# Query-projection prologue: transposed tokens kept as two half buffers, projections spread between transposes, first context split moved earlier

A Trainium2 kernel in raw Bass, reviewed for correctness before it was run.

## The reference

~~~python
import numpy as np
import jax
import jax.numpy as jnp
def _softmax(x, axis=-1):
    return jax.nn.softmax(x, axis=axis)
def _gelu(x):
    return jax.nn.gelu(x, approximate=True)
def _silu(x):
    return jax.nn.silu(x)
def _sigmoid(x):
    return jax.nn.sigmoid(x)
def _layernorm(x, axis=-1, eps=1e-05):
    m = jnp.mean(x, axis=axis, keepdims=True)
    v = jnp.var(x, axis=axis, keepdims=True)
    return (x - m) / jnp.sqrt(v + eps)
def _scatter_add(tgt, idx, src, axis=0):
    return tgt.at[idx].add(src)
def _segment_sum(src, seg, n):
    return jax.ops.segment_sum(src, seg, n)
kernel_name = 'mk_perceiver_d1_seqx_r2_05b1f0'
def setup_inputs(seed: int=0):
    np.random.seed(seed)
    _w = jnp.asarray
    def _rec_inputs():
        import jax
        import jax.numpy as jnp
        _rk = jax.random.key(seed)
        x = -0.0002928 + 1 * jax.random.normal(jax.random.fold_in(_rk, 1), (32, 32, 512), jnp.float32)
        _lenS = 32 - jax.random.randint(jax.random.fold_in(_rk, 7), (32,), 0, max(1, 32 // 4) + 1, jnp.int32)
        _lenS2 = 257 - jax.random.randint(jax.random.fold_in(_rk, 8), (32,), 0, max(1, 257 // 4) + 1, jnp.int32)
        _ctx_1024P = jax.random.normal(jax.random.fold_in(_rk, 11), (32, 16, 512), jnp.float32)
        _ctx_1024c = jax.random.dirichlet(jax.random.fold_in(_rk, 511), 0.3 * jnp.ones((16,), jnp.float32), (32, 257))
        _ctx_1024t = jnp.einsum('bsk,bkd->bsd', _ctx_1024c, _ctx_1024P)
        _ctx_1024t = _ctx_1024t * jax.lax.rsqrt(jnp.mean(jnp.square(_ctx_1024t)) + 1e-12) * 0.953939
        ctx_1024 = -1.39393e-06 + 0.999914 * (_ctx_1024t + 0.3 * jax.random.normal(jax.random.fold_in(_rk, 611), (32, 257, 512), jnp.float32))
        _validS = jnp.arange(32)[None, :] < _lenS[:, None]
        _validS2 = jnp.arange(257)[None, :] < _lenS2[:, None]
        _causal = jnp.tril(jnp.ones((32, 32), dtype=bool))
        mask_1x1xSxS2_ik0 = jnp.where(jnp.broadcast_to(_validS2[0:1, None, None, :], (1, 1, 32, 257)), 0, 1).astype(jnp.int32)
        return (x, ctx_1024, mask_1x1xSxS2_ik0)
    x, ctx_1024, mask_1x1xSxS2_ik0 = _rec_inputs()
    def _L0_xattn_setup():
        import jax, jax.numpy as jnp
        import numpy as np
        import math
        D_MODEL = 512
        N_HEADS = 16
        D_K = D_MODEL // N_HEADS
        B, S = (2, 1024)
        key = jax.random.key(seed)
        ks = jax.random.split(key, 11)
        sc = 1.0 / math.sqrt(D_MODEL)
        inp = {'q': jax.random.normal(ks[0], (B, S, D_MODEL), jnp.float32), 'k': jax.random.normal(ks[1], (B, S, D_MODEL), jnp.float32), 'v': jax.random.normal(ks[2], (B, S, D_MODEL), jnp.float32), 'mask': jnp.tril(jnp.ones((S, S), jnp.int32))[None, None], 'W_q': jax.random.normal(ks[3], (D_MODEL, D_MODEL), jnp.float32) * sc, 'b_q': jnp.zeros((D_MODEL,), jnp.float32), 'W_k': jax.random.normal(ks[4], (D_MODEL, D_MODEL), jnp.float32) * sc, 'b_k': jnp.zeros((D_MODEL,), jnp.float32), 'W_v': jax.random.normal(ks[5], (D_MODEL, D_MODEL), jnp.float32) * sc, 'b_v': jnp.zeros((D_MODEL,), jnp.float32), 'W_o': jax.random.normal(ks[6], (D_MODEL, D_MODEL), jnp.float32) * sc, 'b_o': jnp.zeros((D_MODEL,), jnp.float32)}
        return inp
    _L0_xattn_all = _L0_xattn_setup()
    _L0_xattn_in = {k: v for k, v in _L0_xattn_all.items() if k in ('W_q', 'b_q', 'W_k', 'b_k', 'W_v', 'b_v', 'W_o', 'b_o')}
    del _L0_xattn_all
    def _L0_attn_setup():
        import jax, jax.numpy as jnp
        import numpy as np
        D_MODEL = 512
        NUM_HEADS = 16
        HEAD_DIM = D_MODEL // NUM_HEADS
        LN_EPS = 0.001
        key = jax.random.key(seed)
        ks = jax.random.split(key, 10)
        B, T = (2, 1024)
        s = 1.0 / np.sqrt(D_MODEL)
        return {'x': jax.random.normal(ks[0], (B, T, D_MODEL), dtype=jnp.float32), 'Wq': jax.random.normal(ks[1], (D_MODEL, D_MODEL), dtype=jnp.float32) * s, 'Wk': jax.random.normal(ks[2], (D_MODEL, D_MODEL), dtype=jnp.float32) * s, 'Wv': jax.random.normal(ks[3], (D_MODEL, D_MODEL), dtype=jnp.float32) * s, 'Wg': jax.random.normal(ks[4], (D_MODEL, D_MODEL), dtype=jnp.float32) * s, 'bg': jnp.zeros((D_MODEL,), dtype=jnp.float32), 'Wo': jax.random.normal(ks[5], (D_MODEL, D_MODEL), dtype=jnp.float32) * s, 'bo': jnp.zeros((D_MODEL,), dtype=jnp.float32), 'ln_gamma': jnp.ones((D_MODEL,), dtype=jnp.float32), 'ln_beta': jnp.zeros((D_MODEL,), dtype=jnp.float32)}
    _L0_attn_all = _L0_attn_setup()
    _L0_attn_in = {k: v for k, v in _L0_attn_all.items() if k in ('Wq', 'Wk', 'Wv', 'Wg', 'bg', 'Wo', 'bo', 'ln_gamma', 'ln_beta')}
    del _L0_attn_all
    def _L0_ffn_setup():
        import jax, jax.numpy as jnp
        import numpy as np
        QB = 127.0
        EPS = 1e-05
        def _ste(x, q):
            return x + jax.lax.stop_gradient(q - x)
        def bitlinear(x, W, b):
            w_scale = jnp.clip(jnp.mean(jnp.abs(W)), EPS, None)
            Wq = _ste(W, jnp.clip(jnp.round(W / w_scale), -1.0, 1.0) * w_scale)
            x_scale = jnp.clip(jnp.max(jnp.abs(x), axis=-1, keepdims=True), EPS, None)
            xq = _ste(x, jnp.clip(jnp.round(x * (QB / x_scale)), -QB - 1.0, QB) * (x_scale / QB))
            return jnp.einsum('bnd,hd->bnh', xq, Wq) + b
        key = jax.random.key(seed)
        k0, k1, k2 = jax.random.split(key, 3)
        B, N, D = (8, 2048, 512)
        H = int(D * 4.0)
        x = jax.random.normal(k0, (B, N, D), dtype=jnp.float32)
        W1 = jax.random.normal(k1, (H, D), dtype=jnp.float32) * 0.02
        b1 = jnp.zeros((H,), dtype=jnp.float32)
        W2 = jax.random.normal(k2, (D, H), dtype=jnp.float32) * 0.02
        b2 = jnp.zeros((D,), dtype=jnp.float32)
        return {'x': x, 'W1': W1, 'b1': b1, 'W2': W2, 'b2': b2}
    _L0_ffn_all = _L0_ffn_setup()
    _L0_ffn_in = {k: v for k, v in _L0_ffn_all.items() if k in ('W1', 'b1', 'W2', 'b2')}
    del _L0_ffn_all
    return {'x': x, 'ctx_1024': ctx_1024, 'mask_1x1xSxS2_ik0': mask_1x1xSxS2_ik0, 'L0_xattn_W_q': _L0_xattn_in['W_q'], 'L0_xattn_b_q': _L0_xattn_in['b_q'], 'L0_xattn_W_k': _L0_xattn_in['W_k'], 'L0_xattn_b_k': _L0_xattn_in['b_k'], 'L0_xattn_W_v': _L0_xattn_in['W_v'], 'L0_xattn_b_v': _L0_xattn_in['b_v'], 'L0_xattn_W_o': _L0_xattn_in['W_o'], 'L0_xattn_b_o': _L0_xattn_in['b_o'], 'L0_attn_Wq': _L0_attn_in['Wq'], 'L0_attn_Wk': _L0_attn_in['Wk'], 'L0_attn_Wv': _L0_attn_in['Wv'], 'L0_attn_Wg': _L0_attn_in['Wg'], 'L0_attn_bg': _L0_attn_in['bg'], 'L0_attn_Wo': _L0_attn_in['Wo'], 'L0_attn_bo': _L0_attn_in['bo'], 'L0_attn_ln_gamma': _L0_attn_in['ln_gamma'], 'L0_attn_ln_beta': _L0_attn_in['ln_beta'], 'L0_ffn_W1': _L0_ffn_in['W1'], 'L0_ffn_b1': _L0_ffn_in['b1'], 'L0_ffn_W2': _L0_ffn_in['W2'], 'L0_ffn_b2': _L0_ffn_in['b2']}
def reference(x, ctx_1024, mask_1x1xSxS2_ik0, L0_xattn_W_q, L0_xattn_b_q, L0_xattn_W_k, L0_xattn_b_k, L0_xattn_W_v, L0_xattn_b_v, L0_xattn_W_o, L0_xattn_b_o, L0_attn_Wq, L0_attn_Wk, L0_attn_Wv, L0_attn_Wg, L0_attn_bg, L0_attn_Wo, L0_attn_bo, L0_attn_ln_gamma, L0_attn_ln_beta, L0_ffn_W1, L0_ffn_b1, L0_ffn_W2, L0_ffn_b2):
    import jax
    import jax.numpy as jnp
    def _L0_xattn_ref(q, k, v, mask, W_q, b_q, W_k, b_k, W_v, b_v, W_o, b_o):
        import jax, jax.numpy as jnp
        import numpy as np
        import math
        D_MODEL = 512
        N_HEADS = 16
        D_K = D_MODEL // N_HEADS
        B, S = (2, 1024)
        def split_heads(x):
            b, s, _ = x.shape
            return x.reshape(b, s, N_HEADS, D_K).transpose(0, 2, 1, 3)
        Q = split_heads(q @ W_q + b_q)
        K = split_heads(k @ W_k + b_k)
        V = split_heads(v @ W_v + b_v)
        scores = jnp.einsum('bhqd,bhkd->bhqk', Q, K) / math.sqrt(D_K)
        scores = jnp.where(mask == 0, jnp.float32(-1000000000.0), scores)
        attn = jax.nn.softmax(scores, axis=-1)
        out = jnp.einsum('bhqk,bhkd->bhqd', attn, V)
        out = out.transpose(0, 2, 1, 3).reshape(q.shape[0], -1, D_MODEL)
        return out @ W_o + b_o
    def _L0_attn_ref(x, Wq, Wk, Wv, Wg, bg, Wo, bo, ln_gamma, ln_beta):
        import jax, jax.numpy as jnp
        import numpy as np
        D_MODEL = 512
        NUM_HEADS = 16
        HEAD_DIM = D_MODEL // NUM_HEADS
        LN_EPS = 0.001
        B, T, D = x.shape
        H, dh = (NUM_HEADS, HEAD_DIM)
        def split_heads(z):
            return z.reshape(B, T, H, dh).transpose(0, 2, 1, 3)
        Q = split_heads(x @ Wq)
        K = split_heads(x @ Wk)
        V = split_heads(x @ Wv)
        G = jax.nn.swish(x @ Wg + bg)
        idx = jnp.arange(T, dtype=jnp.float32)
        diff = idx[:, None] - idx[None, :]
        causal = (diff >= 0).astype(jnp.float32)
        gammas = 1.0 - 2.0 ** (-5.0 - jnp.arange(H, dtype=jnp.float32))
        Dmask = gammas[:, None, None] ** jnp.maximum(diff, 0.0) * causal
        scale = float(dh) ** 0.5
        scores = jnp.einsum('bhtd,bhsd->bhts', Q, K) / scale
        ret = jnp.einsum('bhts,bhsd->bhtd', scores * Dmask[None], V)
        ret = ret.transpose(0, 2, 1, 3).reshape(B, T, D)
        mu = jnp.mean(ret, axis=-1, keepdims=True)
        var = jnp.mean(jnp.square(ret - mu), axis=-1, keepdims=True)
        ln = (ret - mu) / jnp.sqrt(var + LN_EPS) * ln_gamma + ln_beta
        return ln * G @ Wo + bo
    def _L0_ffn_ref(x, W1, b1, W2, b2):
        import jax, jax.numpy as jnp
        import numpy as np
        QB = 127.0
        EPS = 1e-05
        def _ste(x, q):
            return x + jax.lax.stop_gradient(q - x)
        def bitlinear(x, W, b):
            w_scale = jnp.clip(jnp.mean(jnp.abs(W)), EPS, None)
            Wq = _ste(W, jnp.clip(jnp.round(W / w_scale), -1.0, 1.0) * w_scale)
            x_scale = jnp.clip(jnp.max(jnp.abs(x), axis=-1, keepdims=True), EPS, None)
            xq = _ste(x, jnp.clip(jnp.round(x * (QB / x_scale)), -QB - 1.0, QB) * (x_scale / QB))
            return jnp.einsum('bnd,hd->bnh', xq, Wq) + b
        h = bitlinear(x, W1, b1)
        h = jax.nn.gelu(h, approximate=False)
        return bitlinear(h, W2, b2)
    x = x + _L0_xattn_ref(_layernorm(x, axis=-1), ctx_1024, ctx_1024, mask_1x1xSxS2_ik0, L0_xattn_W_q, L0_xattn_b_q, L0_xattn_W_k, L0_xattn_b_k, L0_xattn_W_v, L0_xattn_b_v, L0_xattn_W_o, L0_xattn_b_o)
    x = x + _L0_attn_ref(_layernorm(x, axis=-1), L0_attn_Wq, L0_attn_Wk, L0_attn_Wv, L0_attn_Wg, L0_attn_bg, L0_attn_Wo, L0_attn_bo, L0_attn_ln_gamma, L0_attn_ln_beta)
    x = x + _L0_ffn_ref(_layernorm(x, axis=-1), L0_ffn_W1, L0_ffn_b1, L0_ffn_W2, L0_ffn_b2)
    return x
_drawn_inputs = setup_inputs
def setup_inputs(seed=0):
    import zlib
    import numpy as np
    out = dict(_drawn_inputs(seed))
    spreads = {'L0_xattn_b_q': (0.0, 0.1),
     'L0_xattn_b_k': (0.0, 0.8),
     'L0_xattn_b_v': (0.0, 0.1),
     'L0_xattn_b_o': (0.0, 0.1),
     'L0_attn_bg': (0.0, 0.1),
     'L0_attn_bo': (0.0, 0.1),
     'L0_attn_ln_gamma': (1.0, 0.2),
     'L0_attn_ln_beta': (0.0, 0.1),
     'L0_ffn_b1': (0.0, 0.324),
     'L0_ffn_b2': (0.0, 0.1)}
    factors = {}
    for name, (base, spread) in spreads.items():
        noise = np.random.default_rng([zlib.crc32(name.encode()), seed]).standard_normal(out[name].shape)
        drawn = base * np.exp(spread * noise) if base else spread * noise
        out[name] = jnp.asarray(drawn.astype(out[name].dtype))
    for name, factor in factors.items():
        out[name] = (out[name] * factor).astype(out[name].dtype)
    return out
~~~

## The kernel before

This version passed the check below.

Parts that the change does not touch are left out, as marked.

~~~python
from contextlib import ExitStack
import numpy as np
import concourse.bass as bass
from concourse import mybir
ALU = mybir.AluOpType
ACT = mybir.ActivationFunctionType
AX_X = mybir.AxisListType.X
F32 = mybir.dt.float32
F32R = mybir.dt.float32r
BF16 = mybir.dt.bfloat16
I32 = mybir.dt.int32
RADD = bass.bass_isa.ReduceOp.add
P = 128
B, S, D = 32, 32, 512
KEYS = 257
KPAD = KEYS + 1
H, DH = 16, 32
C = D // P
HG = P // DH
T = B * S // P
SPT = P // S
FF = 2048
FC = FF // P
SCALE = float(DH) ** -0.5
MASKED = -(2.0 ** 100)
ROUND = 1.5 * 2.0 ** 23
QB = 127.0
ATT_EPS, RET_EPS, QUANT_EPS = 1e-5, 1e-3, 1e-5
BIG = 3.0e38
BASE = 16512
def build_block(nc, x, ctx_t, last_t, mask, head_mask, ident, decay,
                w_xq, w_xk, w_xv, w_xo, w_q, w_k, w_v, w_g, w_o, w_1, w_2,
                b_xq, b_xk, b_xv, b_xo, b_g, b_o, gamma, beta, b_1, b_2, last_values, out):
    with ExitStack() as stack:
        def sb(name, shape, dt, offset):
            return nc.alloc_sbuf_tensor_at(name, [P] + shape, dt, offset=BASE + offset)
        def pair(name, shape, offset):
            size = 4 * int(np.prod(shape))
            return [sb(f"{name}_{p}", shape, F32R, offset + size * i) for i, p in enumerate(("high", "low"))]
        def sem(name):
            return stack.enter_context(nc.semaphore(name))
        K = 1024
        X = sb("X", [T, D], F32, 0)
# ... lines 44 to 55 left out
        x_norm, t_norm = norm_vectors("x", T), norm_vectors("t", 1)
        r_norm, y_norm = norm_vectors("r", 1), norm_vectors("y", 1)
        eps_ln, eps_retention = vec("eps_ln", [T]), vec("eps_retention", [1])
        minus_half, minus_one = vec("minus_half", [T]), vec("minus_one", [2])
        nmax, rowsum, rrow = vec("nmax", [C]), vec("rowsum", [C]), vec("rrow", [C])
        bxq, bxk, bxv = vec("bxq", [C]), vec("bxk", [C]), vec("bxv", [C])
        carrier = vec("carrier", [8])
        hmask = vec("hmask", [HG])
        w_sums, w_pairs = vec("w_sums", [2, C]), vec("w_pairs", [2, 2])
        w_both, w_total = vec("w_both", [2]), vec("w_total", [2])
        w_scale, w_inv = vec("w_scale", [2]), vec("w_inv", [2])
        y_quant, h_quant = vec("y_quant", [4]), vec("h_quant", [4])
        lastT = vec("lastT", [C, B])
        U = 51 * K
        assert small_at <= U
        R = U + 80 * K
        END = 229344 - BASE
        wk, wv = pair("wk", [C, D], U), pair("wv", [C, D], U + 16 * K)
        qT = pair("qT", [C, B * S], U + 32 * K)
        OT = sb("OT", [C, B * S], F32, U + 64 * K)
        row_xo = sb("row_xo", [D], F32, U + 64 * K)
        xT, wxq = pair("xT", [C, B * S], R), pair("wxq", [C, D], R + 32 * K)
        stage = [sb(f"stage{i}", [C, D], F32, R + 48 * K + 8 * K * i) for i in range(2)]
        xn = sb("xn", [2, D], F32, R + 64 * K)
        vlast = sb("vlast", [D], F32, R + 68 * K)
        ctxs = [pair("ctx0", [C, KPAD], R), pair("ctx1", [C, KPAD], R + 8256)]
        kT = pair("kT", [C, KPAD], R + 16512)
        at = R + 24768
        vals = sb("vals", [2, 2, D], F32, at)
        qbd = [pair("qbd0", [C, HG, S], at + 8 * K), pair("qbd1", [C, HG, S], at + 12 * K)]
        pT = sb("pT", [2, C, P], F32, at + 16 * K)
        last_part, o_sb = sb("last_part", [C, DH], F32, at + 20 * K), sb("o_sb", [C, DH], F32, at + 20 * K + 512)
        mbias = sb("mbias", [KEYS], F32, at + 22 * K)
        assert at + 22 * K + 4 * KEYS <= R + 48 * K
        at = R + 64 * K
        probs = sb("probs", [C, KEYS], F32, at)
        mask_i = sb("mask_i", [KEYS], I32, at + 6208 + 4128)
        mbias_early = sb("mbias_early", [KEYS], F32, at + 6208 + 4128 + 1056)
        raw = sb("raw", [C, KPAD], F32, at + 6208)
        v_last = [sb(f"v_last{i}", [C, DH], F32, at + 4160 + 512 * i) for i in range(2)]
        assert at + 6208 + 4128 + 1056 + 4 * KEYS <= END
        wxo = pair("wxo", [C, D], U + 48 * K)
        oT = pair("oT", [C, B * S], R)
        wt = {n: pair("w" + n, [C, D], U + 16 * K * m) for m, n in enumerate("qkvgo")}
        dec = sb("dec", [HG, C, P], F32, R + 32 * K)
        row_b1 = sb("row_b1", [FF], F32, R + 40 * K)
        row_gamma, row_beta, row_bg, row_bo, row_b2 = (
            sb(f"row_{n}", [D], F32, R + 64 * K + 2 * K * m) for m, n in enumerate(("gamma", "beta", "bg", "bo", "b2")))
        tn, rT_sb = sb("tn", [D], F32, R), sb("rT_sb", [C, P], F32, R)
        tT = pair("tT", [C, P], R + 2 * K)
        q_sb, k_sb = sb("q_sb", [D], F32, R + 6 * K), sb("k_sb", [D], F32, R + 8 * K)
        tqT, tkT = sb("tqT", [C, P], F32, R + 10 * K), sb("tkT", [C, P], F32, R + 12 * K)
        gT = pair("gT", [C, P], R + 10 * K)
        v_sb, z_sb, th_sb = (sb(n, [D], F32, R + (14 + 2 * m) * K) for m, n in enumerate(("v_sb", "z_sb", "th_sb")))
        s_sb = sb("s_sb", [HG, C, P], F32, R + 20 * K)
# ... lines 111 to 115 left out
        bank = [stack.enter_context(nc.psum_tensor(f"bank{i}", [P, 512], F32)) for i in range(8)]
# ... lines 117 to 122 left out
        x_stats, x_moments, x_veps, x_rstd = sem("x_stats"), sem("x_moments"), sem("x_veps"), sem("x_rstd")
        x_scaled, x_turned, xT_high, xT_low = sem("x_scaled"), sem("x_turned"), sem("xT_high"), sem("xT_low")
        last_projected, last_kept, last_stored = sem("last_projected"), sem("last_kept"), sem("last_stored")
        q_projected, q_high, q_low = sem("q_projected"), sem("q_high"), sem("q_low")
        context_landed, context_high, context_split = sem("context_landed"), sem("context_high"), sem("context_split")
        last_landed, heads_spread = [sem("last0_landed"), sem("last1_landed")], sem("heads_spread")
        keys_projected, keys_high, keys_low = sem("keys_projected"), sem("keys_high"), sem("keys_low")
        values_projected, values_kept = sem("values_projected"), sem("values_kept")
        scores_ready, scores_masked, exps_ready = sem("scores_ready"), sem("scores_masked"), sem("exps_ready")
        sums_inverted, probs_ready = sem("sums_inverted"), sem("probs_ready")
# ... lines 133 to 158 left out
        block = stack.enter_context(nc.Block())
        def later(n):
            return not isinstance(n, int) or n >= 1
        def hold(dve, place, signal, value):
# ... lines 163 to 166 left out
        def product(pe, to, left, right):
# ... lines 168 to 171 left out
            return last
        staged_weights = [(w_xq, wxq), (w_xk, wk), (w_xv, wv), (w_xo, wxo)] + [
            (w, wt[n]) for w, n in ((w_q, "q"), (w_k, "k"), (w_v, "v"), (w_g, "g"), (w_o, "o"))]
        small = [(bxq[:, :], b_xq), (bxk[:, :], b_xk), (bxv[:, :], b_xv),
# ... lines 176 to 183 left out
        QKVG_BANK = (0, 1, 3, 2)
        S_BANK = (5, 6, 3, 1)
        UP_BANK = (5, 6, 3, 4)
        @block.sync
        def _(sp):
# ... lines 189 to 194 left out
            def load_tokens(k):
                part = slice(2 * k, 2 * k + 2)
                sp.dma_start(X[:, part, :], x.rearrange("(t p) d -> p t d", p=P)[:, part, :]).then_inc(x_landed[k], 16)
            load_tokens(0)
            load_tokens(1)
# ... lines 200 to 204 left out
            sp.wait_ge(inputs_set, 2)
            sp.dma_start(raw[:, :, 0:KEYS], ctx_t[:, :, 0, :].rearrange("c p k -> p c k")).then_inc(context_landed, 16)
            sp.wait_ge(last_kept, 1)
            sp.dma_start(last_values, vlast[0:B, :].rearrange("b (j w) -> b j w", j=HG)).then_inc(last_stored, 16)
# ... lines 209 to 214 left out
            def load(b, par):
                sp.wait_ge(context_split, b)
                sp.dma_start(raw[:, :, 0:KEYS],
                             ctx_t[:, :, bass.ds(b, 1), :].rearrange("c p b k -> p c (b k)")).then_inc(context_landed, 16)
                if later(b - 1):
                    sp.wait_ge(last_weighed, b - 1)
                load_last(b, par)
# ... lines 222 to 232 left out
                load_weight(n)
            with sp.Fori(0, T) as t:
                sp.wait_ge(out_ready, t + 1)
                sp.dma_start(out[bass.ds(t * P, P), :], X[:, bass.ds(t, 1), :].rearrange("p t d -> p (t d)")).then_inc(stored, 16)
            sp.wait_ge(stored, 16 * T)
        @block.tensor
        def _(pe):
            def turn_x(t):
                pe.wait_ge(x_scaled, t + 1)
                if t >= 2:
                    pe.wait_ge(xT_low, t - 1)
                for c in range(C):
                    last = pe.transpose(bank[t % 2][:, c * P:(c + 1) * P], xn[:, t % 2, c * P:(c + 1) * P], idf[:, :])
                last.then_inc(x_turned, 1)
            def project_queries(n):
                half, g = n // C, n % C
                if g == 0:
                    pe.wait_ge(xT_low, (half + 1) * C)
                if n >= C:
                    pe.wait_ge(q_low, n - C + 1)
                product(pe, bank[4 + n % 4][:, :], lambda i, c: wxq[i][:, c, g * P:(g + 1) * P],
                        lambda j, c: xT[j][:, c, half * 512:(half + 1) * 512]).then_inc(q_projected, 1)
            pe.wait_ge(ident_landed, 16)
            for t in range(C):
                turn_x(t)
            pe.wait_ge(weights_low, 1)
            for k in range(2):
                project_queries(2 * k)
                project_queries(2 * k + 1)
                turn_x(4 + 2 * k)
                turn_x(5 + 2 * k)
            pe.wait_ge(small_landed, 16 * len(small))
            project_queries(4)
            project_queries(5)
            staged_ready(pe, 2)
            for c in range(C):
                last = pe.matmul(bank[2][0:B, :], lastT[:, c, :], stage[0][:, c, :], start=(c == 0), stop=(c == C - 1))
            last.then_inc(last_projected, 1)
            project_queries(6)
            project_queries(7)
            pe.wait_ge(weights_low, 3)
            def project_keys(b, par):
                pe.wait_ge(context_split, b + 1)
                for m in range(C):
                    if m == 0 and later(b):
                        pe.wait_ge(keys_low, 4 * b)
                    if m in (1, 2) and later(b):
                        pe.wait_ge(values_kept, 2 * b - 2 + m)
                    if m == 3:
                        pe.wait_ge(keys_low, 4 * b + 1)
                    product(pe, bank[m % 3][:, 0:KPAD], lambda i, c: wk[i][:, c, m * P:(m + 1) * P],
                            lambda j, c: ctxs[par][j][:, c, :]).then_inc(keys_projected, 1)
            def project_values(b, par, half):
                pe.wait_ge(keys_low, 4 * b + 2 + half)
                product(pe, bank[1 + half][:, :], lambda i, c: ctxs[par][i][:, c, half * P:(half + 1) * P],
                        lambda j, c: wv[j][:, c, :]).then_inc(values_projected, 1)
            def score(b, par):
                pe.wait_ge(heads_spread, 2 * b + 2)
                pe.wait_ge(keys_low, 4 * b + 4)
                if later(b):
                    pe.wait_ge(probs_kept, 2 * b)
                for g in range(C):
# ... lines 295 to 305 left out
            def mix(b, par):
                pe.wait_ge(probs_kept, 2 * b + 2)
                pe.wait_ge(values_kept, 2 * b + 2)
                if later(b):
                    pe.wait_ge(mixed_kept, b)
                for g in range(C):
# ... lines 312 to 321 left out
            def sequence(b, par):
                project_keys(b, par)
                if later(b - 1):
                    turn_mixed(b - 2)
                project_values(b, par, 0)
                if later(b):
                    turn(b - 1)
                project_values(b, par, 1)
                if later(b):
                    mix(b - 1, 1 - par)
                score(b, par)
# ... lines 333 to 343 left out
            for t in range(T):
                if t >= 2:
                    pe.wait_ge(o_added, t - 1)
                product(pe, bank[t % 2][:, :], lambda i, c: oT[i][:, c, t * P:(t + 1) * P],
                        lambda j, c: wxo[j][:, c, :]).then_inc(o_projected, 1)
            pe.wait_ge(o_added, T)
            pe.wait_ge(weights_low, len(staged_weights))
            def turn_tokens(t):
                pe.wait_ge(t_scaled, t + 1)
                if later(t):
                    pe.wait_ge(gates_biased, t)
                for c in range(C):
                    last = pe.transpose(bank[2][:, c * P:(c + 1) * P], tn[:, c * P:(c + 1) * P], idf[:, :])
                last.then_inc(t_turned, 1)
            def project_tokens(t, n, ffn=True):
                if n == 0:
                    pe.wait_ge(tT_low, t + 1)
                    if ffn:
                        pe.wait_ge(yT_kept, t - 1)
                if n == 1 and later(t):
                    pe.wait_ge(s_decayed, 4 * t)
                if n == 2 and ffn:
                    pe.wait_ge(h_biased, 4 * (t - 2) + 3)
                if n == 3 and later(t):
                    pe.wait_ge(gT_low, t)
                product(pe, bank[QKVG_BANK[n]][:, :], lambda i, c: tT[i][:, c, :],
                        lambda j, c: wt["qkvg"[n]][j][:, c, :]).then_inc(t_projected, 1)
            def turn_queries_keys(t):
                for n, source in enumerate((q_sb, k_sb)):
# ... lines 373 to 407 left out
            def project_gated(t, ffn=True):
                pe.wait_ge(gT_low, t + 1)
                if ffn:
                    pe.wait_ge(h_biased, 4 * t)
                product(pe, bank[4][:, :], lambda i, c: gT[i][:, c, :],
                        lambda j, c: wt["o"][j][:, c, :]).then_inc(r_projected, 1)
            def turn_quantised(t):
                pe.wait_ge(y_ready, t + 1)
# ... lines 416 to 467 left out
                    turn_retained(t)
                if back:
                    feed_up(t - 1, (2, 3))
            turn_tokens(0)
            tail(0, back=False, down=False)
            tail(1, down=False)
            with pe.Fori(2, T - 1) as t:
                tail(t)
            tail(T - 1, more=False)
            tail(T, front=False, more=False)
            tail(T + 1, front=False, back=False, more=False)
        @block.scalar
        def _(act):
            act.dma_start(idf[:, :], ident).then_inc(ident_landed, 16)
            for dst, src in small:
                act.dma_start(dst, src).then_inc(small_landed, 16)
            def split_weight(n):
                staged_ready(act, n)
                act.activation(staged_weights[n][1][0][:, :, :], stage[n % 2][:, :, :], ACT.Copy).then_inc(weights_high, 1)
            def x_high(t):
                act.wait_ge(x_turned, t + 1)
                act.activation(xT[0][:, :, t * P:(t + 1) * P], bank[t % 2][:, :].rearrange("p (c n) -> p c n", c=C),
                               ACT.Copy).then_inc(xT_high, 1)
            def queries_high(n):
                half, g = n // C, n % C
                act.wait_ge(q_projected, n + 1)
                act.activation(qT[0][:, g, half * 512:(half + 1) * 512], bank[4 + n % 4][:, :], ACT.Identity,
                               bias=bxq[:, g:g + 1]).then_inc(q_high, 1)
            for t in range(C):
                x_high(t)
                if t == 1:
                    split_weight(0)
            act.wait_ge(small_landed, 16 * len(small))
            for k in range(2):
                queries_high(2 * k)
                queries_high(2 * k + 1)
                x_high(4 + 2 * k)
                x_high(5 + 2 * k)
            split_weight(1)
            queries_high(4)
            queries_high(5)
            split_weight(2)
            act.wait_ge(last_projected, 1)
            act.activation(vlast[0:B, :].rearrange("b (j g w) -> b g j w", j=HG, g=C),
                           bank[2][0:B, :].rearrange("b (g j w) -> b g j w", g=C, j=HG), ACT.Copy).then_inc(last_kept, 1)
            queries_high(6)
            queries_high(7)
            def keep_keys(b, m):
                act.wait_ge(keys_projected, 4 * b + m + 1)
                act.activation(kT[0][:, m, :], bank[m % 3][:, 0:KPAD], ACT.Identity,
                               bias=bxk[:, m:m + 1]).then_inc(keys_high, 1)
            def exponentiate(b, g):
                act.wait_ge(scores_masked, 4 * b + g + 1)
                act.activation(probs[:, g, :], probs[:, g, :], ACT.Exp, bias=nmax[:, g:g + 1], scale=-1.0,
                               accum_out=rowsum[:, g:g + 1]).then_inc(exps_ready, 1)
            def keep_values(b, par, half):
                act.wait_ge(values_projected, 2 * b + half + 1)
                act.activation(vals[:, par, half, :], bank[1 + half][:, :], ACT.Copy).then_inc(values_kept, 1)
            def keep_turned(b):
                for half in range(2):
# ... lines 528 to 533 left out
            def sequence(b, par):
                if later(b):
                    exponentiate(b - 1, 0)
                    exponentiate(b - 1, 1)
                keep_keys(b, 0)
                if later(b):
                    exponentiate(b - 1, 2)
                    exponentiate(b - 1, 3)
                for m in range(1, C):
                    keep_keys(b, m)
                if later(b - 1):
                    keep_output(b - 2)
                keep_values(b, par, 0)
                if later(b):
                    keep_turned(b - 1)
                keep_values(b, par, 1)
# ... lines 550 to 568 left out
            act.wait_ge(heads_spread, 2 * B)
            split_weight(3)
            keep_turned(B - 1)
            keep_output(B - 1)
# ... lines 573 to 575 left out
            for n in range(4, len(staged_weights)):
                if n == 7:
                    act.wait_ge(o_projected, T)
                if n == 8:
                    act.wait_ge(o_low, C)
                split_weight(n)
            def tokens_high(t):
                act.wait_ge(t_turned, t + 1)
# ... lines 584 to 591 left out
            def activate_hidden(t):
                for n in range(4):
                    act.wait_ge(h_biased, 4 * t + n + 1)
                    part = h_sb[:, n * 512:(n + 1) * 512]
                    act.activation(part, part, ACT.Gelu).then_inc(h_active, 1)
            def tail(t, front=True, back=True, down=True, more=True):
                if down:
# ... lines 599 to 634 left out
        def _(pool):
# ... lines 636 to 654 left out
            def spread_heads(b, par):
                if later(b - 1):
                    pool.wait_ge(scores_ready, 4 * (b - 1))
                for i in range(2):
# ... lines 659 to 674 left out
            def scale_weights():
                steps = (
                    lambda: pool.tensor_tensor(w_pairs[:, :, :], w_sums[:, :, 0:2], w_sums[:, :, 2:4], ALU.add),
                    lambda: pool.tensor_tensor(w_both[:, :], w_pairs[:, :, 0], w_pairs[:, :, 1], ALU.add),
                    lambda: pool.partition_all_reduce(w_total[:, :], w_both[:, :], P, RADD),
                    lambda: pool.tensor_scalar(w_scale[:, :], w_total[:, :], 1.0 / (FF * D), QUANT_EPS, ALU.mult, ALU.max),
                    lambda: pool.tensor_tensor(w_inv[:, :], w_scale[:, :], minus_one[:, :], ALU.pow))
                for n, step in enumerate(steps):
                    step().then_inc(ffn_scaled, 1)
                    pool.wait_ge(ffn_scaled, n + 1)
            def quantise_chunk(n, between):
# ... lines 686 to 690 left out
                pool.wait_ge(ffn_step, 3 * m + 1)
                pool.tensor_scalar(at, at, ROUND, 1.0, ALU.subtract, ALU.min).then_inc(ffn_step, 1)
                pool.wait_ge(ffn_step, 3 * m + 2)
                between()
                pool.tensor_scalar(to, at, -1.0, None, ALU.max).then_inc(ffn_step, 1)
                pool.wait_ge(ffn_step, 3 * m + 3)
                if n + 2 < 16:
# ... lines 698 to 708 left out
            for n in range(8, 16):
                spread_heads(2 * n - 6, 0)
                quantise_chunk(n, lambda: spread_heads(2 * n - 5, 1))
            with pool.Fori(13, B // 2) as i:
                spread_heads(2 * i, 0)
# ... lines 714 to 735 left out
        def _(dve):
            def split_weight(n):
                dve.wait_ge(weights_high, n + 1)
                high, low = staged_weights[n][1]
                dve.tensor_tensor(low[:, :, :], stage[n % 2][:, :, :], high[:, :, :].bitcast(F32),
                                  ALU.subtract).then_inc(weights_low, 1)
            def measure_x(k):
                dve.wait_ge(x_landed[k], 16)
                for t in (2 * k, 2 * k + 1):
                    dve.bn_stats(x_norm[0][:, t, :], X[:, t, :]).then_inc(x_stats, 1)
                for t in (2 * k, 2 * k + 1):
                    dve.wait_ge(x_stats, t + 1)
                    dve.bn_aggr(x_norm[1][:, t, :], x_norm[0][:, t, :]).then_inc(x_moments, 1)
            def scale_x(t):
                dve.wait_ge(x_rstd, t // 2 + 1)
                dve.wait_ge(x_moments, t + 1)
                if t >= 2:
                    dve.wait_ge(x_turned, t - 1)
                dve.tensor_scalar(xn[:, t % 2, :], X[:, t, :], x_norm[1][:, t, 0:1], x_norm[3][:, t:t + 1],
                                  ALU.subtract, ALU.mult).then_inc(x_scaled, 1)
            def x_low(t):
                dve.wait_ge(xT_high, t + 1)
                part = (slice(None), slice(None), slice(t * P, (t + 1) * P))
                dve.tensor_tensor(xT[1][part], bank[t % 2][:, :].rearrange("p (c n) -> p c n", c=C),
                                  xT[0][part].bitcast(F32), ALU.subtract).then_inc(xT_low, 1)
            def queries_low(n):
                half, g = n // C, n % C
                dve.wait_ge(q_high, n + 1)
                part = (slice(None), g, slice(half * 512, (half + 1) * 512))
                dve.scalar_tensor_tensor(out=qT[1][part], in0=bank[4 + n % 4][:, :], scalar=bxq[:, g:g + 1],
                                         in1=qT[0][part].bitcast(F32), op0=ALU.add, op1=ALU.subtract).then_inc(q_low, 1)
            dve.memset(raw[:, :, KEYS:KPAD], 0.0).then_inc(inputs_set, 1)
            measure_x(0)
            scale_x(0)
            measure_x(1)
            scale_x(1)
            x_low(0)
            scale_x(2)
            x_low(1)
            split_weight(0)
            scale_x(3)
            x_low(2)
            x_low(3)
            dve.wait_ge(small_landed, 16 * len(small))
            dve.wait_ge(ident_landed, 16)
            dve.tensor_scalar(mbias_early[:, :], mask_i[:, :], 0, MASKED, ALU.is_equal, ALU.mult).then_inc(inputs_set, 1)
            dve.tensor_copy(idb[:, :], idf[:, :]).then_inc(inputs_set, 1)
            measure_x(2)
            measure_x(3)
            scale_x(4)
            scale_x(5)
            queries_low(0)
            queries_low(1)
            x_low(4)
            scale_x(6)
            x_low(5)
            scale_x(7)
            queries_low(2)
            queries_low(3)
            x_low(6)
            x_low(7)
            split_weight(1)
            queries_low(4)
            queries_low(5)
            split_weight(2)
            queries_low(6)
            queries_low(7)
            dve.tensor_copy(mbias[:, :], mbias_early[:, :]).then_inc(inputs_set, 1)
            dve.wait_ge(inputs_set, 4)
            dve.wait_ge(residual_biased, 1)
            def split_context(b, par):
                dve.wait_ge(context_landed, 16 * b + 16)
                if later(b - 1):
                    dve.wait_ge(values_projected, 2 * (b - 1))
                high, low = ctxs[par]
                dve.tensor_copy(high[:, :, :], raw[:, :, :]).then_inc(context_high, 1)
                dve.wait_ge(context_high, b + 1)
                dve.tensor_tensor(low[:, :, :], raw[:, :, :], high[:, :, :].bitcast(F32),
                                  ALU.subtract).then_inc(context_split, 1)
            def mask_scores(b, g):
                if g == 0 and later(b):
                    hold(dve, 5, last_weighed, b)
                hold(dve, g, scores_ready, 4 * b + g + 1)
                dve.tensor_tensor_reduce(out=probs[:, g, :], in0=bank[4 + g][:, 0:KEYS], in1=mbias[:, :], scale=-SCALE,
                                         scalar=BIG, op0=ALU.add, op1=ALU.min,
                                         accum_out=nmax[:, g:g + 1]).then_inc(scores_masked, 1)
            def keep_keys_low(b, m):
                dve.wait_ge(keys_high, 4 * b + m + 1)
                dve.scalar_tensor_tensor(out=kT[1][:, m, :], in0=bank[m % 3][:, 0:KPAD], scalar=bxk[:, m:m + 1],
                                         in1=kT[0][:, m, :].bitcast(F32), op0=ALU.add, op1=ALU.subtract).then_inc(keys_low, 1)
            def invert_sums(b, pair_):
                dve.wait_ge(exps_ready, 4 * b + 2 * pair_ + 2)
                part = slice(2 * pair_, 2 * pair_ + 2)
                dve.reciprocal(rrow[:, part], rowsum[:, part]).then_inc(sums_inverted, 1)
            def normalise(b, g):
                dve.wait_ge(sums_inverted, 2 * b + g // 2 + 1)
                dve.tensor_scalar(probs[:, g, :], probs[:, g, :], rrow[:, g:g + 1], None, ALU.mult).then_inc(probs_ready, 1)
            def weigh_last(b, par, nth):
                dve.wait_ge(last_landed[par], 16 * nth + 16)
                if later(b):
                    dve.wait_ge(mixed_kept, b)
                hold(dve, 6, probs_ready, 4 * b + 4)
# ... lines 838 to 851 left out
            def sequence(b, par, nth, more=True):
                if later(b):
                    for g in range(C):
                        mask_scores(b - 1, g)
                keep_keys_low(b, 0)
                keep_keys_low(b, 1)
                if later(b):
                    invert_sums(b - 1, 0)
                    normalise(b - 1, 0)
                    normalise(b - 1, 1)
                keep_keys_low(b, 2)
                if later(b):
                    invert_sums(b - 1, 1)
                    normalise(b - 1, 2)
                    normalise(b - 1, 3)
                keep_keys_low(b, 3)
                if more:
                    split_context(b + 1, 1 - par)
                if later(b):
                    weigh_last(b - 1, 1 - par, nth + par - 1)
                    keep_mixed(b - 1)
            split_context(0, 0)
            sequence(0, 0, 0)
            sequence(1, 1, 0)
            with dve.Fori(1, B // 2 - 1) as i:
                sequence(2 * i, 0, i)
                sequence(2 * i + 1, 1, i)
            sequence(B - 2, 0, B // 2 - 1)
            sequence(B - 1, 1, B // 2 - 1, more=False)
            for g in range(C):
                mask_scores(B - 1, g)
            softmax(B - 1)
            split_weight(3)
            weigh_last(B - 1, 1, B // 2 - 1)
            keep_mixed(B - 1)
            for g in range(C):
                dve.wait_ge(o_high, g + 1)
                dve.scalar_tensor_tensor(out=oT[1][:, g, :], in0=OT[:, g, :], scalar=bxv[:, g:g + 1],
                                         in1=oT[0][:, g, :].bitcast(F32), op0=ALU.add, op1=ALU.subtract).then_inc(o_low, 1)
            split_weight(4)
            for t in range(T):
                dve.wait_ge(o_projected, t + 1)
                dve.tensor_tensor(X[:, t, :], X[:, t, :], bank[t % 2][:, :], ALU.add).then_inc(o_added, 1)
                if t in (2, 4):
                    split_weight(5 + (t - 2) // 2)
            split_weight(7)
            split_weight(8)
            dve.wait_ge(rows_landed, 16 * len(tail_rows))
            dve.wait_ge(o_added, T)
# ... lines 901 to 906 left out
            def normalise_tokens(t):
                moments_of(tile(t), t_norm, t_stats, t_moments, t + 1, 4)
                dve.wait_ge(t_rstd, t + 1)
                dve.tensor_scalar(tn[:, :], tile(t), t_norm[1][:, 0, 0:1], t_norm[3][:, 0:1],
                                  ALU.subtract, ALU.mult).then_inc(t_scaled, 1)
            def tokens_low(t):
                dve.wait_ge(tT_high, t + 1)
                dve.tensor_tensor(tT[1][:, :, :], bank[2][:, :].rearrange("p (c n) -> p c n", c=C),
                                  tT[0][:, :, :].bitcast(F32), ALU.subtract).then_inc(tT_low, 1)
            def quantiser(scales, step, n, weight):
                dve.wait_ge(step, 4 * n + 1)
                dve.tensor_scalar(scales[:, 1:2], scales[:, 0:1], QUANT_EPS, 1.0 / QB, ALU.max, ALU.mult).then_inc(step, 1)
                dve.wait_ge(step, 4 * n + 2)
                dve.reciprocal(scales[:, 2:3], scales[:, 1:2]).then_inc(step, 1)
                dve.tensor_scalar(scales[:, 3:4], scales[:, 1:2], w_scale[:, weight:weight + 1], None, ALU.mult).then_inc(step, 1)
                dve.wait_ge(step, 4 * n + 4)
            def quantise_tokens(t, between=None):
                moments_of(tile(t), y_norm, y_stats, y_moments, t + 1, 5)
                if between:
                    between()
                dve.wait_ge(y_rstd, t + 1)
                dve.tensor_scalar(y_sb[:, :], tile(t), y_norm[1][:, 0, 0:1], y_norm[3][:, 0:1],
                                  ALU.subtract, ALU.mult).then_inc(y_scaled, 1)
                dve.wait_ge(y_scaled, t + 1)
                dve.tensor_reduce(y_quant[:, 0:1], y_sb[:, :], AX_X, ALU.max, apply_absolute_value=True).then_inc(y_step, 1)
                quantiser(y_quant, y_step, t, 0)
                dve.tensor_scalar(y_sb[:, :], y_sb[:, :], y_quant[:, 2:3], ROUND, ALU.mult, ALU.add).then_inc(y_rounded, 1)
                dve.wait_ge(y_rounded, t + 1)
                dve.tensor_scalar(yq[:, :], y_sb[:, :], ROUND, QB, ALU.subtract, ALU.min).then_inc(y_ready, 1)
            def bias_hidden(t, n):
                part = slice(n * 512, (n + 1) * 512)
                dve.wait_ge(hidden, 4 * t + n + 1)
                dve.scalar_tensor_tensor(out=h_sb[:, part], in0=bank[UP_BANK[n]][:, :], scalar=y_quant[:, 3:4],
                                         in1=row_b1[:, part], op0=ALU.mult, op1=ALU.add).then_inc(h_biased, 1)
            def gate(t):
                dve.wait_ge(t_projected, 4 * t + 4)
# ... lines 943 to 956 left out
            def quantise_hidden(t, half):
                part = slice(half * FF // 2, (half + 1) * FF // 2)
                dve.tensor_scalar(h_sb[:, part], h_sb[:, part], h_quant[:, 2:3], ROUND, ALU.mult, ALU.add).then_inc(h_rounded, 1)
                dve.wait_ge(h_rounded, 2 * t + half + 1)
                dve.tensor_scalar(hq[:, part], h_sb[:, part], ROUND, QB, ALU.subtract, ALU.min).then_inc(h_ready, 1)
            def scale_retained(t):
                dve.wait_ge(r_turned, t + 1)
                moments_of(bank[7][:, :], r_norm, r_stats, r_moments, t + 1, 6)
                dve.wait_ge(r_moments, t + 1)
                dve.scalar_tensor_tensor(out=r_sb[:, :], in0=bank[7][:, :], scalar=r_norm[1][:, 0, 0:1],
                                         in1=row_gamma[:, :], op0=ALU.subtract, op1=ALU.mult).then_inc(r_scaled, 1)
            def gate_retained(t):
                dve.wait_ge(r_rstd, t + 1)
# ... lines 970 to 975 left out
            def add_forward(t):
                part = h_sb[:, 0:D]
                dve.wait_ge(ffn_projected, t + 1)
                dve.scalar_tensor_tensor(out=part, in0=bank[7][:, :], scalar=h_quant[:, 3:4],
                                         in1=row_b2[:, :], op0=ALU.mult, op1=ALU.add).then_inc(ffn_biased, 1)
                dve.wait_ge(ffn_biased, t + 1)
                dve.tensor_tensor(tile(t), tile(t), part, ALU.add).then_inc(out_ready, 1)
                dve.wait_ge(out_ready, t + 1)
            def gated_low(t):
                dve.wait_ge(gT_high, t + 1)
                dve.scalar_tensor_tensor(out=gT[1][:, :, :], in0=bank[2][:, :].rearrange("p (c n) -> p c n", c=C),
                                         scalar=0.5, in1=gT[0][:, :, :].bitcast(F32), op0=ALU.mult,
                                         op1=ALU.subtract).then_inc(gT_low, 1)
            def add_retained(t):
                dve.wait_ge(r_projected, t + 1)
# ... lines 991 to 1060 left out
def kernel(**inputs):
# ... lines 1062 to 1065 left out
    args = {n: nc.dram_tensor(f"in_{n}", a.shape, mybir.dt.from_np(a.dtype), kind="ExternalInput").ap()
            for n, a in arrays.items()}
    last_values = nc.dram_tensor("last_values", (B, HG, C * DH), F32, kind="Internal").ap()
    out = nc.dram_tensor("out", (B * S, D), F32, kind="ExternalOutput").ap()
# ... lines 1070 to 1073 left out
~~~

## The change

The transposed, normalised tokens `xT` become two high/low pairs, one per half of the token range, so that the first half's memory is free once the first four query projections have read it. The first context split can then write `ctx0` over that half while the second half is still being projected, and the key projections can start sooner. The first query projections are also spread out, one between each two token transposes, and the split of the first weight moves behind one more token on the vector engine. The arithmetic is meant to stay the same.

~~~diff
--- before.py
+++ after.py
@@ -73,9 +73,10 @@
         wk, wv = pair("wk", [C, D], U), pair("wv", [C, D], U + 16 * K)
         qT = pair("qT", [C, B * S], U + 32 * K)
         OT = sb("OT", [C, B * S], F32, U + 64 * K)
         row_xo = sb("row_xo", [D], F32, U + 64 * K)
-        xT, wxq = pair("xT", [C, B * S], R), pair("wxq", [C, D], R + 32 * K)
+        xT = [pair(f"xT{half}", [C, 512], R + 16 * K * half) for half in range(2)]
+        wxq = pair("wxq", [C, D], R + 32 * K)
         stage = [sb(f"stage{i}", [C, D], F32, R + 48 * K + 8 * K * i) for i in range(2)]
         xn = sb("xn", [2, D], F32, R + 64 * K)
         vlast = sb("vlast", [D], F32, R + 68 * K)
         ctxs = [pair("ctx0", [C, KPAD], R), pair("ctx1", [C, KPAD], R + 8256)]
@@ -250,18 +251,19 @@
                     pe.wait_ge(xT_low, (half + 1) * C)
                 if n >= C:
                     pe.wait_ge(q_low, n - C + 1)
                 product(pe, bank[4 + n % 4][:, :], lambda i, c: wxq[i][:, c, g * P:(g + 1) * P],
-                        lambda j, c: xT[j][:, c, half * 512:(half + 1) * 512]).then_inc(q_projected, 1)
+                        lambda j, c: xT[half][j][:, c, :]).then_inc(q_projected, 1)
             pe.wait_ge(ident_landed, 16)
             for t in range(C):
                 turn_x(t)
             pe.wait_ge(weights_low, 1)
             for k in range(2):
-                project_queries(2 * k)
-                project_queries(2 * k + 1)
+                project_queries(k)
                 turn_x(4 + 2 * k)
                 turn_x(5 + 2 * k)
+            project_queries(2)
+            project_queries(3)
             pe.wait_ge(small_landed, 16 * len(small))
             project_queries(4)
             project_queries(5)
             staged_ready(pe, 2)
@@ -485,9 +487,9 @@
                 staged_ready(act, n)
                 act.activation(staged_weights[n][1][0][:, :, :], stage[n % 2][:, :, :], ACT.Copy).then_inc(weights_high, 1)
             def x_high(t):
                 act.wait_ge(x_turned, t + 1)
-                act.activation(xT[0][:, :, t * P:(t + 1) * P], bank[t % 2][:, :].rearrange("p (c n) -> p c n", c=C),
+                act.activation(xT[t // C][0][:, :, t % C * P:(t % C + 1) * P], bank[t % 2][:, :].rearrange("p (c n) -> p c n", c=C),
                                ACT.Copy).then_inc(xT_high, 1)
             def queries_high(n):
                 half, g = n // C, n % C
                 act.wait_ge(q_projected, n + 1)
@@ -498,12 +500,13 @@
                 if t == 1:
                     split_weight(0)
             act.wait_ge(small_landed, 16 * len(small))
             for k in range(2):
-                queries_high(2 * k)
-                queries_high(2 * k + 1)
+                queries_high(k)
                 x_high(4 + 2 * k)
                 x_high(5 + 2 * k)
+            queries_high(2)
+            queries_high(3)
             split_weight(1)
             queries_high(4)
             queries_high(5)
             split_weight(2)
@@ -754,28 +757,37 @@
                 dve.tensor_scalar(xn[:, t % 2, :], X[:, t, :], x_norm[1][:, t, 0:1], x_norm[3][:, t:t + 1],
                                   ALU.subtract, ALU.mult).then_inc(x_scaled, 1)
             def x_low(t):
                 dve.wait_ge(xT_high, t + 1)
-                part = (slice(None), slice(None), slice(t * P, (t + 1) * P))
-                dve.tensor_tensor(xT[1][part], bank[t % 2][:, :].rearrange("p (c n) -> p c n", c=C),
-                                  xT[0][part].bitcast(F32), ALU.subtract).then_inc(xT_low, 1)
+                high, low = [part[:, :, t % C * P:(t % C + 1) * P] for part in xT[t // C]]
+                dve.tensor_tensor(low, bank[t % 2][:, :].rearrange("p (c n) -> p c n", c=C),
+                                  high.bitcast(F32), ALU.subtract).then_inc(xT_low, 1)
             def queries_low(n):
                 half, g = n // C, n % C
                 dve.wait_ge(q_high, n + 1)
                 part = (slice(None), g, slice(half * 512, (half + 1) * 512))
                 dve.scalar_tensor_tensor(out=qT[1][part], in0=bank[4 + n % 4][:, :], scalar=bxq[:, g:g + 1],
                                          in1=qT[0][part].bitcast(F32), op0=ALU.add, op1=ALU.subtract).then_inc(q_low, 1)
+            def split_context(b, par):
+                dve.wait_ge(context_landed, 16 * b + 16)
+                if later(b - 1):
+                    dve.wait_ge(values_projected, 2 * (b - 1))
+                high, low = ctxs[par]
+                dve.tensor_copy(high[:, :, :], raw[:, :, :]).then_inc(context_high, 1)
+                dve.wait_ge(context_high, b + 1)
+                dve.tensor_tensor(low[:, :, :], raw[:, :, :], high[:, :, :].bitcast(F32),
+                                  ALU.subtract).then_inc(context_split, 1)
             dve.memset(raw[:, :, KEYS:KPAD], 0.0).then_inc(inputs_set, 1)
             measure_x(0)
             scale_x(0)
             measure_x(1)
             scale_x(1)
             x_low(0)
             scale_x(2)
             x_low(1)
-            split_weight(0)
             scale_x(3)
             x_low(2)
+            split_weight(0)
             x_low(3)
             dve.wait_ge(small_landed, 16 * len(small))
             dve.wait_ge(ident_landed, 16)
             dve.tensor_scalar(mbias_early[:, :], mask_i[:, :], 0, MASKED, ALU.is_equal, ALU.mult).then_inc(inputs_set, 1)
@@ -784,35 +796,27 @@
             measure_x(3)
             scale_x(4)
             scale_x(5)
             queries_low(0)
-            queries_low(1)
             x_low(4)
             scale_x(6)
             x_low(5)
             scale_x(7)
+            queries_low(1)
+            x_low(6)
+            x_low(7)
             queries_low(2)
             queries_low(3)
-            x_low(6)
-            x_low(7)
             split_weight(1)
             queries_low(4)
             queries_low(5)
             split_weight(2)
+            split_context(0, 0)
             queries_low(6)
             queries_low(7)
             dve.tensor_copy(mbias[:, :], mbias_early[:, :]).then_inc(inputs_set, 1)
             dve.wait_ge(inputs_set, 4)
             dve.wait_ge(residual_biased, 1)
-            def split_context(b, par):
-                dve.wait_ge(context_landed, 16 * b + 16)
-                if later(b - 1):
-                    dve.wait_ge(values_projected, 2 * (b - 1))
-                high, low = ctxs[par]
-                dve.tensor_copy(high[:, :, :], raw[:, :, :]).then_inc(context_high, 1)
-                dve.wait_ge(context_high, b + 1)
-                dve.tensor_tensor(low[:, :, :], raw[:, :, :], high[:, :, :].bitcast(F32),
-                                  ALU.subtract).then_inc(context_split, 1)
             def mask_scores(b, g):
                 if g == 0 and later(b):
                     hold(dve, 5, last_weighed, b)
                 hold(dve, g, scores_ready, 4 * b + g + 1)
@@ -869,9 +873,8 @@
                     split_context(b + 1, 1 - par)
                 if later(b):
                     weigh_last(b - 1, 1 - par, nth + par - 1)
                     keep_mixed(b - 1)
-            split_context(0, 0)
             sequence(0, 0, 0)
             sequence(1, 1, 0)
             with dve.Fori(1, B // 2 - 1) as i:
                 sequence(2 * i, 0, i)
~~~

## The check

The check is the build for the chip, then a run in the instruction-level simulator with its race detector on. The run must end, and the outputs must be finite and agree with the reference within bounds. The ways it can end:

A. it passes
B. a data race: two accesses to the same memory (SBUF, PSUM or DRAM) that nothing orders, a PSUM bank conflict among them
C. a semaphore race: a wait that different increments can meet, or an increment or clear that is not ordered with a wait and can change what the wait sees
D. deadlock or hang: instructions wait on each other for ever, whether the build finds the cycle, the simulator stops, or the run times out
E. NaN or inf turns up in an output or on the way
F. wrong values: finite, but they differ from the reference by more than the check allows
G. a read of memory that was never written or still holds another tile's data, or an access out of bounds
H. the build refuses the kernel: no space, an operand or instruction that the hardware rules do not allow, or a check of the builder such as low-precision accumulation
I. the chip stops the program with an error

## The review, before the run

**Overlay of `ctx0` on `xT`.** `ctx0` fills R..R+8256. The new `xT0` has high at R..R+8K and low at R+8K..R+16K, so `ctx0` covers all of high and 64 bytes of low. `xT1` starts at R+16K and is untouched.
- The last readers of `xT0` are the PE products n=0..3. `split_context(0, 0)` follows `queries_low(3)`, which waits `q_high` 4, which ACT raises after `q_projected` 4. Safe.
- `ctx1` ends at R+16512, 128 bytes into `xT1`. It is written after `queries_low(7)`. Safe.
- `kT` (high by ACT, low by DVE) and `vals` (by ACT) are written after keys or values that PE issues behind `project_queries(7)`. Safe.

**Pad column of `raw`.** The split now precedes `dve.wait_ge(inputs_set, 4)`. The memset still reaches it through SP's `wait_ge(inputs_set, 2)`, the DMA and `context_landed` 16. Safe.

**Interleave.**
- PE runs q0, turns 4 and 5, q1, turns 6 and 7, q2, q3, and ACT mirrors it.
- DVE's `scale_x(6)` and `scale_x(7)` need `x_turned` 5 and 6. `queries_low(1)` needs q1, which follows turn 5. `turn_x(7)` needs `xT_low` 6 and `x_scaled` 8, both issued earlier on DVE. There is no cycle.
- `split_weight(0)` after `x_low(2)` only delays `weights_low` 1. `turn_x(3)` needs `xT_low` 2, so nothing circular arises.
- Increment totals are unchanged: 8 each for `xT_low` and `q_low`, and one `context_split` per sequence.

**Indices.** `t // C`, `t % C * P` and `xT[half][j][:, c, :]` select the same tokens as before. Numerics are unchanged.

**PSUM banks at the first keys.** `project_keys(0)` writes banks 0, 1 and 2 for m=0..2. With b=0 both `later(b)` waits drop out, so `pe.wait_ge(context_split, b + 1)` is the only gate inside it before m=3.
- Banks 0 and 1 were last read by `x_high` and `x_low` of t=6 and 7. `project_queries(4)` waited `xT_low` 8. Safe.
- Banks 4 to 7 are next written by `score(0)`, behind `keys_low` 4, which DVE raises after `queries_low(7)`. Safe.
- Bank 2 holds the last-key values. PE writes `bank[2][0:B, :]` and raises `last_projected`. ACT reads it into `vlast` and raises `last_kept`. The only visible waiter on `last_kept` is SP.

**What kept PE off bank 2.** In the old order, ACT's `vlast` copy precedes `queries_high(6)`. Its `q_high` 7 gates `queries_low(6)` on DVE, and the split came after that, so `context_split` 1 implied that ACT had finished reading bank 2. The new order puts `split_context(0, 0)` before `queries_low(6)`, and that chain is cut.

**Remaining edges into PE before m=2:**
- `q_low` 3 and 4, from `project_queries(6)` and `project_queries(7)`, reach back to `queries_high(3)`.
- `weights_low` 3 reaches back to ACT's `split_weight(2)`, which comes before `act.wait_ge(last_projected, 1)`.
- `context_split` 1 reaches back to the same `weights_high` 3 and to `context_landed` 16. SP issues that DMA before `sp.wait_ge(last_kept, 1)`.
- m=3 waits `keys_low` 1, which is after m=2 has been issued.

None of these includes the ACT copy. The m=2 product writes all 128 partitions of bank 2, columns 0..257, while ACT may still read partitions 0..31, columns 0..511. That is an unordered read and write of the same PSUM bytes. The Trainium skill's PSUM page says a TensorE write beside a ScalarE access in the same bank and quadrant must be guarded by a semaphore.

In practice ACT may usually finish first, so the values could be right, but a detector that goes by ordering should report it. A `pe.wait_ge(last_kept, 1)` before the first key product would close it. The left-out PE lines after `sequence` could hold one, but the old version had no need of it.

**Least trust:** `project_keys(0)`, m=2, against the `vlast` copy.

Chances: A 11%, B 82%, C 2%, D 2%, E 0.5%, F 1%, G 0.5%, H 0.5%, I 0.5%.
Forecast: B.

## The result

The version failed with a data race.

~~~text
PsumBankConflict: PSUM bank conflict (core 0): PE WRITE(bank2) and the earlier Activation READ(bank2) both use PSUM bank 2, partitions 0-31, and nothing orders them: the earlier instruction is Activation instruction #29 and engine PE is only synchronized with Activation instructions through #28. Two engines may not access one 2048-byte PSUM bank within the same 32-partition quadrant at the same time, reads included and whether or not their bytes overlap (here partitions 0-31 on Activation and 0-127 on PE): the bank is one single-ported RAM per partition and the hardware does not arbitrate. On trn2 the NEFF runs to completion and NRT reports TRAINIUM_NC_ERROR_TYPE_PSUM_COLLISION (NRT_EXEC_COMPLETED_WITH_ERR, code 1004), a colliding read can return corrupted data and a colliding Activation or DVE write is mostly dropped; measured for every pairing of a PE write, an Activation read or write and a DVE read or write in one block, clean across quadrants and across banks. Order the two with a semaphore wait, or put them on different banks. (neuron-cc's scheduler fences such pairs, in a pass concourse does not run; Tile serializes the accesses to each PSUM bank.)
Prior Instruction I-2002 : ACT Activation wait:S[last_projected]>=1 out=[dt.float32@vlast_108_set:[[512, 32], [32, 4], [128, 4], [1, 32]]] in=[dt.float32@bank2_set:[[512, 32], [1, 512]], 0, 1, 0] func=ActivationFunctionType.Copy  update:S[last_kept]++1
Current Instruction I-459 :  PE Matmult out=[dt.float32@bank2_set:[[512, 128], [1, 258]]] in=[dt.float32r@ctx0_high_109_set:[[1032, 128], [1, 258]], dt.float32r@wk_high_91_set+256:[[2048, 128], [1, 128]]] start_tensor_calc=True stop_tensor_calc=False tile_size=(128, 128) tile_position=(0, 0) 
~~~

## The repair

A later version passed the same check. Against the failing version:

~~~diff
--- before.py
+++ after.py
@@ -262,19 +262,19 @@
                 turn_x(4 + 2 * k)
                 turn_x(5 + 2 * k)
             project_queries(2)
             project_queries(3)
             pe.wait_ge(small_landed, 16 * len(small))
             project_queries(4)
             project_queries(5)
             staged_ready(pe, 2)
             for c in range(C):
-                last = pe.matmul(bank[2][0:B, :], lastT[:, c, :], stage[0][:, c, :], start=(c == 0), stop=(c == C - 1))
+                last = pe.matmul(bank[3][0:B, :], lastT[:, c, :], stage[0][:, c, :], start=(c == 0), stop=(c == C - 1))
             last.then_inc(last_projected, 1)
             project_queries(6)
             project_queries(7)
             pe.wait_ge(weights_low, 3)
             def project_keys(b, par):
                 pe.wait_ge(context_split, b + 1)
                 for m in range(C):
                     if m == 0 and later(b):
                         pe.wait_ge(keys_low, 4 * b)
@@ -506,19 +506,19 @@
                 x_high(5 + 2 * k)
             queries_high(2)
             queries_high(3)
             split_weight(1)
             queries_high(4)
             queries_high(5)
             split_weight(2)
             act.wait_ge(last_projected, 1)
             act.activation(vlast[0:B, :].rearrange("b (j g w) -> b g j w", j=HG, g=C),
-                           bank[2][0:B, :].rearrange("b (g j w) -> b g j w", g=C, j=HG), ACT.Copy).then_inc(last_kept, 1)
+                           bank[3][0:B, :].rearrange("b (g j w) -> b g j w", g=C, j=HG), ACT.Copy).then_inc(last_kept, 1)
             queries_high(6)
             queries_high(7)
             def keep_keys(b, m):
                 act.wait_ge(keys_projected, 4 * b + m + 1)
                 act.activation(kT[0][:, m, :], bank[m % 3][:, 0:KPAD], ACT.Identity,
                                bias=bxk[:, m:m + 1]).then_inc(keys_high, 1)
             def exponentiate(b, g):
                 act.wait_ge(scores_masked, 4 * b + g + 1)
                 act.activation(probs[:, g, :], probs[:, g, :], ACT.Exp, bias=nmax[:, g:g + 1], scale=-1.0,
~~~

## Which parts matter

Each of these was run through the same check:

- only the part of the repair at lines 271 to 271 (from `last = pe.matmul(bank[2][0:B, :], lastT[:, c, :], stage[0][:, c, :], s`) of the failing version: read memory that it had not written, or went out of bounds ("RuntimeError: Attempt to read data for psum tensor bank2 (id: 3) accessed memory that's uninitialized")
- only the part of the repair at lines 515 to 515 (from `bank[2][0:B, :].rearrange("b (g j w) -> b g j w", g=C, j=HG), ACT.Copy`) of the failing version: read memory that it had not written, or went out of bounds ("RuntimeError: Attempt to read data for psum tensor bank3 (id: 4) accessed memory that's uninitialized")

## Why

**The lines.** The fault comes from moving `split_context(0, 0)` on the vector engine. Before the change it ran after `queries_low(7)`. After the change it stands between `split_weight(2)` and `queries_low(6)`. No access to bank 2 was edited.

**The two accesses.** PE writes the last-key values with `pe.matmul(bank[2][0:B, :], ...)` and raises `last_projected`. ACT waits for that and copies the bank into `vlast`. This is the tool's prior instruction: 32 partitions by 512 columns, `wait:S[last_projected]>=1`.

The current instruction is a matmul of `ctx0_high` and `wk_high_91_set+256` into bank 2, with 258 columns (KPAD). Offset 256 is m·P with m=2 and c=0, and m % 3 = 2 gives bank 2. It must belong to b=0: for later b, m=2 first waits on `values_kept`, which ACT raises after the `vlast` copy.

**The old order.** In ACT's program the copy precedes `queries_high(6)`, which makes `q_high` 7. On DVE, `queries_low(6)` waits for `q_high` 7, and the first split came later. So `context_split` 1, which PE awaits in `pe.wait_ge(context_split, b + 1)`, implied that the copy was done. No visible PE line waits on `last_kept`; only SP visibly does.

**The new order.** The split now follows `split_weight(2)` on DVE. That waits for `weights_high` 3, raised by ACT's own `split_weight(2)`, the step directly before the copy in code order.

PE's other routes to ACT reach no further. `weights_low` 3 ends at the same activation. `q_low` 4, awaited by `project_queries(7)`, ends at `queries_high(3)`. `keys_low` 1 is awaited only at m=3, after m=2. This fits the tool's words: PE is synchronised with Activation "through #28", and the copy is "#29". The instruction numbers cannot be counted out in full, because `small` is partly left out.

**The repair.** Both lines move the last-key product and its copy from bank 2 to bank 3.
- PE's write and ACT's read still pair through `last_projected`.
- The key products use banks 0, 1 and 2 (`bank[m % 3]`), and the value products use banks 1 and 2 (`bank[1 + half]`).
- In the prologue, the token turns use banks 0 and 1, and the query products use banks 4 to 7.

So the write that lost its ordering no longer meets the read, and the early split stays. This cures the shared use and does not merely silence the checker. It adds no wait.

The first later user of bank 3 cannot be identified from the visible lines. That it is ordered after the copy rests on the passing run.

**The part runs.** The two lines are one edit. With only the matmul moved, ACT read a bank 2 that had not been written. With only the copy moved, it read an unwritten bank 3. Each gave the uninitialised read that the tool printed.

**What is not settled.**
- No run reverts only the position of `split_context(0, 0)`, so the cause is read from the order of waits plus the "#28" in the message.
- The split of `xT` into halves makes the early split legal in SBUF. The respaced query projections change no access to bank 2. Neither was run alone.
- `pe.wait_ge(last_kept, 1)` before the m=2 product should also order the pair (not run).

## On a chip

It could do harm: the Trainium skill's PSUM page says a TensorE write beside a ScalarE read in one bank and quadrant raises PSUM_COLLISION with status 1004, and the colliding read mostly gets wrong data. If PE got there wholly before the copy, the overwritten columns of `vlast` would be wrong with no collision at all, by the code. Whether the two ever meet in time is not shown; PE has two query products and two key products to do in between, so ACT may usually be finished.

## The review in hindsight

The review was right in letter, pair and cause. The deciding step was to ask what had kept PE off bank 2 in the old order, rather than only what the new order needs: "`context_split` 1 implied that ACT had finished reading bank 2. The new order puts `split_context(0, 0)` before `queries_low(6)`, and that chain is cut."

It then listed the latest visible edges from ACT into PE before m=2 and found where each ends. The furthest, at ACT's `split_weight(2)`, is the step just before the copy, which agrees with the tool's "through #28".

It named the instruction that the tool stopped at, `project_keys(0)` with m=2, with the right partitions and columns. Its proposed wait on `last_kept` was not run. The repair that passed used a bank which the visible prologue leaves idle.

## What to carry to other kernels

When an instruction that raises a semaphore is moved earlier on its engine, list what its old place implied about other engines, not only what it reads and writes itself. Here a wait on `context_split` also guarded a PSUM bank that the split never touches. For each PSUM bank that is written behind that semaphore, follow the writer's waits, and those before it on its engine, back to the last access by each other engine and see whether one reaches it. If none does, add a wait on that access's own semaphore or give the product another bank, changing the write and the read together and checking the new bank's other users in the same way.
